# A change to a kernel

A Trainium2 kernel in Tile. Each change is traced through the code before it is run; then its result is given, and at the end why.

## The inputs

From the reference program:

~~~python
kernel_name = 'mk_rec_standalone_d1_rec_9f20fc'
def setup_inputs(seed: int = 0):
    np.random.seed(seed)
    _w = jnp.asarray
    def _rec_inputs():
        import jax
        import jax.numpy as jnp
        _rk = jax.random.key(seed)
        r_sparse_embedding = -9.29491e-06 + 0.100016 * jax.random.normal(jax.random.fold_in(_rk, 1), (1024, 39, 64), jnp.float32)
        return r_sparse_embedding
    r_sparse_embedding = _rec_inputs()
    def _L0_rec_setup():
        import jax, jax.numpy as jnp
        import numpy as np
        B, F, E = (2048, 39, 64)
        HID = [64, 64, 64]
        def _cin_layer(Xk, X0, W, b):
            O = W.shape[0]
            Hk, Fdim = (Xk.shape[1], X0.shape[1])
            Wr = W.reshape(O, Hk, Fdim)
            return jnp.einsum('bhe,bfe,ohf->boe', Xk, X0, Wr) + b[None, :, None]
        key = jax.random.key(seed)
        ks = jax.random.split(key, 10)
        x = jax.random.normal(ks[0], (B, F, E), dtype=jnp.float32) * 0.1
        in0, in12 = (F * F, F * HID[0])
        W0 = jax.random.normal(ks[1], (HID[0], in0), dtype=jnp.float32) * 0.02
        b0 = jnp.zeros((HID[0],), dtype=jnp.float32)
        W1 = jax.random.normal(ks[2], (HID[1], in12), dtype=jnp.float32) * 0.02
        b1 = jnp.zeros((HID[1],), dtype=jnp.float32)
        W2 = jax.random.normal(ks[3], (HID[2], in12), dtype=jnp.float32) * 0.02
        b2 = jnp.zeros((HID[2],), dtype=jnp.float32)
        fc_w = jax.random.normal(ks[4], (1, sum(HID)), dtype=jnp.float32) * 0.05
        fc_b = jnp.zeros((1,), dtype=jnp.float32)
        return {'sparse_embedding': x, 'W0': W0, 'b0': b0, 'W1': W1, 'b1': b1, 'W2': W2, 'b2': b2, 'fc_w': fc_w, 'fc_b': fc_b}
    _L0_rec_all = _L0_rec_setup()
    _L0_rec_in = {k: v for k, v in _L0_rec_all.items() if k in ('W0', 'b0', 'W1', 'b1', 'W2', 'b2', 'fc_w', 'fc_b', )}
    del _L0_rec_all
    return {
        "r_sparse_embedding": r_sparse_embedding,
        "L0_rec_W0": _L0_rec_in["W0"],
        "L0_rec_b0": _L0_rec_in["b0"],
        "L0_rec_W1": _L0_rec_in["W1"],
        "L0_rec_b1": _L0_rec_in["b1"],
        "L0_rec_W2": _L0_rec_in["W2"],
        "L0_rec_b2": _L0_rec_in["b2"],
        "L0_rec_fc_w": _L0_rec_in["fc_w"],
        "L0_rec_fc_b": _L0_rec_in["fc_b"],
    }
~~~

## The kernel

This version passes the check below. Parts that the changes do not touch are left out, as marked.

~~~python
from contextlib import ExitStack
from itertools import zip_longest
import concourse.bass as bass
import concourse.tile as tile
from concourse import mybir
from concourse._compat import with_exitstack
F32 = mybir.dt.float32
I32 = mybir.dt.int32
AF = mybir.ActivationFunctionType
ALU = mybir.AluOpType
AX = mybir.AxisListType
B, F, E, H = 1024, 39, 64, 64
FH = F * H
FT = F + 1
NG = 3
K = NG * F
NX = 128 - K
NT = 5
STEP = (0, 2, 2, 3, 1)
BASE = (0, 35, 11, 1, 17)
OFFSET = (0, 1, 3, 2, -1)
ONLY = 9
PAIRS = ((0, 1), (0, 2), (3, 1), (3, 2), (0, 4), (3, 4))
NPAIR = len(PAIRS)
SQUARE = 32
NCHUNK = NPAIR + 2
MM = 512
SUB = 1024
BLK = 2048
NA = 10
NQ = NA // 2
NW = 3
NF = F // NW
BB = BLK // E
SB = SUB // E
NBLK = B // BB
NTAB = 3
NY = 3
TILES = 4
ROWS = 128 // TILES
NPART = NBLK // 2
WHOLE = (0, 1, NPART - 1)
SHIFT = (0, 1, 2, 3, 7, 11, 15, 19)
NK, NG5 = 4, 5
REST = F - ROWS
LEFT = len(SHIFT)
RIGHT = LEFT + 1
NSLOT = RIGHT + NG5
ODD = NK * NG5 + NK
LINEAR = ODD + 1
NTURN = (LINEAR + TILES) // TILES
YB = B // 4
U_STEPS = ((10, -29), (20, -8), (23, -2), (25, -36), (28, 32))
V_STEPS = ((0, -3), (20, 6), (25, 33), (28, -35), (31, -39))
def label(i, row):
    if row < K:
        return (row % F + BASE[i] + STEP[i] * (row // F)) % F
    e = row - K
    if i == NT - 1 and e < ONLY:
        return F
    return 3 * e + (e >= ONLY) + (e > ONLY) + OFFSET[i]
def small_labels(r):
    u = 4 + r + 2 * min(r, 23) + sum(by for at, by in U_STEPS if r >= at)
    return u, u + sum(by for at, by in V_STEPS if r >= at)
def split(labels, taken):
    rows = []
    for row, ab in enumerate(labels):
        key = tuple(sorted(ab))
        if key not in taken:
            taken.add(key)
            rows.append((row, *ab))
    runs = []
    while rows:
        n = 1
        if len(rows) > 1:
            by = [y - x for x, y in zip(rows[0], rows[1])]
            kind = (rows[0][1] == rows[0][2], rows[0][2] == F)
            while (
                n < len(rows)
                and by[0] == 1
                and by[1] > 0
                and by[2] == (0 if kind[1] else by[1])
                and [y - x for x, y in zip(rows[n - 1], rows[n])] == by
                and (rows[n][1] == rows[n][2], rows[n][2] == F) == kind
            ):
                n += 1
        row, p, q = rows[0]
        runs.append((row, n, p, q, by[1] if n > 1 else 1, by[2] if n > 1 else 1))
        rows = rows[n:]
    return runs
_taken = set()
RUNS = [
    split([(label(i, row), label(k, row)) for row in range(128)], _taken) for i, k in PAIRS
]
RUNS.append(split([small_labels(r) for r in range(SQUARE)], _taken))
RUNS.append(split([(small_labels(r)[0], F) for r in range(SQUARE)], _taken))
assert _taken == {(a, b) for a in range(F) for b in range(a, FT)}
assert max(2 * s + b for s, b in zip(STEP, BASE)) <= F
@with_exitstack
def cin_kernel(ctx: ExitStack, tc: tile.TileContext, x, w0t, b0, w1, b1, w2, b2, fc_w, fc_b, out):
    nc = tc.nc
    PSUM = bass.MemoryType.PSUM
    DRAM = bass.MemoryType.DRAM
    const = ctx.enter_context(tc.tile_pool(name="const", bufs=1))
    dram = ctx.enter_context(tc.tile_pool(name="dram", bufs=1, space=DRAM))
    prods = ctx.enter_context(tc.tile_pool(name="prods", bufs=4))
    psum = ctx.enter_context(tc.tile_pool(name="psum", bufs=8, space=PSUM))
    ctx.enter_context(tc.manual_schedule())
    xv = x.rearrange("b f e -> f b e")
    xd = [dram.tile([2 * FT, BLK], F32, name=f"xd{k}") for k in range(NTAB)]
    xh = [dram.tile([F, SUB], F32, name=f"xh{k}") for k in range(2)]
    def bank(name):
        return psum.tile([128, MM], F32, name=name, tag="po")
    def load(n, engine=nc.sync):
        first = n % 2 * FT
        engine.dma_start(
            xd[n // 2 % NTAB][first : first + F].rearrange("f (b e) -> f b e", e=E),
            xv[:, n * BB : (n + 1) * BB, :],
        )
    def behind(work, product):
        if product is not None:
            info = mybir.DependencyInfo(mybir.DependencyClass.Sync, mybir.DependencyReason.DATA)
            tc.add_manual_dep(work.ins, product.ins.name, info, reason="one transfer per product")
    def gather_rows(dst, table, k, product=None):
        work = nc.gpsimd.indirect_dma_start(
            dst, None, table, bass.IndirectOffsetOnAxis(ap=lists[:, k : k + 1], axis=0)
        )
        behind(work, product)
    def issued():
        return nc.gpsimd.memset(flag, 0.0)
    def tiles_of(n):
        return rt[(n + (n // 2 == NPART - 1)) % 2]
    def roll(n, tiles=range(NT), product=None):
        for i in tiles:
            k = n % 2 * NT + i
            gather_rows(tiles_of(n)[:, i], xd[n // 2 % NTAB][: FT if k < NT else 2 * FT], k, product)
    def roll_small(n):
        table = xd[n // 2 % NTAB].rearrange("f (t c) -> (f t) c", c=SUB)
        for k, dst in enumerate((ut, vt)):
            gather_rows(dst[n // 2 % 2], table, 2 * NT + k)
    wa = const.tile([128, NCHUNK, 3 * H], F32, name="wa")
    columns = const.tile([128, 3], F32, name="columns")
    v2 = const.tile([128, 128], F32, name="v2")
    v2v = v2.rearrange("p (low s b) -> p low s b", s=2, b=32)
    twice = const.tile([128, H, 2], F32, name="twice")
    b2s = const.tile([H, 1], F32, name="b2s")
    b1s = const.tile([128, 1], F32, name="b1s")
    b0s = const.tile([128, 1], F32, name="b0s")
    fc0s = columns[:, 1:2]
    fcb = const.tile([NY * 32, 1], F32, name="fcb")
    wfin = const.tile([H + F, 1], F32, name="wfin")
    kfin = const.tile([NY * 32, 1], F32, name="kfin")
    lists = const.tile([128, 2 * NT + 2], I32, name="lists")
    seat = const.tile([128, 1], F32, name="seat")
    place = const.tile([128, 1], I32, name="place")
    narrow = const.tile([128, NSLOT], I32, name="narrow")
    shift_of = const.tile([128, NSLOT], F32, name="shift_of")
    rt = [const.tile([128, NT, BLK], F32, name=f"r{k}") for k in range(2)]
    ut = [const.tile([128, SUB], F32, name=f"u{k}") for k in range(2)]
    vt = [const.tile([128, SUB], F32, name=f"v{k}") for k in range(2)]
    flag = const.tile([1, 1], F32, name="flag")
    ones = const.tile([16, 2, 128], F32, name="ones")
    ones1 = const.tile([16, 2, 128], F32, name="ones1")
    both = const.tile([128, F * FT], F32, name="both")
    pairs = const.tile([128, NCHUNK, 128], F32, name="pairs")
    unit = const.tile([128, 128], F32, name="unit")
    signs = {}
    def product(n, c, cols=slice(0, BLK), p=None):
        if p is None:
            p = prods.tile([128, BLK], F32, name="p", tag="p")
        if c < NPAIR:
            i, k = PAIRS[c]
            r = tiles_of(n)
            done = nc.vector.tensor_tensor(p[:, cols], r[:, i, cols], r[:, k, cols], ALU.mult)
            if (n, c) in signs:
                behind(done, signs.pop((n, c)))
        else:
            nc.vector.tensor_tensor(p[:, 0:SUB], ut[n // 2 % 2], vt[n // 2 % 2], ALU.mult)
        return p
    prep = tc.tile_pool(name="prep", bufs=1)
    with prep as prep:
        w2s = prep.tile([128, FH // 2], F32, name="w2s")
        w1s = prep.tile([128, FH // 2], F32, name="w1s")
        w0s = prep.tile([NW * F, NF * H], F32, name="w0s")
        flat = prep.tile([128, 4, NA, 32], F32, name="flat")
        fcrow = prep.tile([1, 3 * H], F32, name="fcrow")
        fcrow2 = prep.tile([1, 2, H, 2], F32, name="fcrow2")
        fc2 = prep.tile([128, H], F32, name="fc2")
        warm = prep.tile([1, 1], F32, name="warm")
        apart = prep.tile([128, 128], I32, name="apart")
        shifts = prep.tile([128, 3, NT], F32, name="shifts")
        steps_at = prep.tile([128, 2, 5], F32, name="steps_at")
        steps_by = prep.tile([128, 2, 5], F32, name="steps_by")
        lane = prep.tile([128, 1], I32, name="lane")
        parity = prep.tile([128, 2], I32, name="parity")
        mask = prep.tile([128, 2], F32, name="mask")
# ... lines 197 to 200 left out
        nc.vector.memset(wfin[0:H], 1.0)
        nc.sync.dma_start(fcrow, fc_w)
        def load_half(k):
            nc.scalar.dma_start(
                xh[k].rearrange("f (b e) -> b f e", e=E), x[k * SB : (k + 1) * SB]
            )
# ... lines 207 to 212 left out
        nc.gpsimd.iota(apart, pattern=[[1, 128]], base=0, channel_multiplier=-1)
        nc.scalar.copy(warm, warm)
        nc.scalar.copy(
            pairs.rearrange("p c n -> p (c n)"),
            nc.const_aps.tensor(0.0, (128, NCHUNK * 128), F32),
        )
        pv = [bank("pv") for _ in range(2)]
# ... lines 220 to 222 left out
        small = bank("small")
        def spin(n=1, cols=MM // 2):
            for _ in range(n):
                nc.tensor.matmul(
                    idle[:, 0:cols],
                    nc.const_aps.tensor(1.0, (128, 128), F32),
                    nc.const_aps.tensor(1.0, (128, cols), F32),
                    start=True,
                    stop=True,
                )
        spin(3)
        spin(1, MM // 4)
        tmp = prep.tile([128, 16], F32, name="tmp")
        wide = prep.tile([128, 5, NT], F32, name="wide")
        fields_of = prep.tile([128, NT], F32, name="fields_of")
        used = [0]
        def new():
            used[0] += 1
            return tmp[:, used[0] - 1 : used[0]]
        def step(x, at, by, out=None):
            out = new() if out is None else out
            nc.vector.tensor_scalar(out, x, at, by, ALU.is_ge, ALU.mult)
            return out
        def fused(out, x, scalar, y, op0, op1):
            nc.vector.scalar_tensor_tensor(out, x, scalar, y, op0, op1)
        row, j, f0, late, v, extra = (new() for _ in range(6))
# ... lines 249 to 257 left out
        one = ones[0:1, 0, 0:1]
        def double(dst, src):
            for s in range(2):
                nc.gpsimd.tensor_copy(dst[:, :, s], src)
        def turn(dst, row):
            nc.tensor.matmul(dst, row, one, start=True, stop=True)
        def turn_row(h, at, row, k):
            turn(small[h : h + H, at : at + 1], row[:, k * H : k * H + H])
        def turn_twice(at, row, k):
            turn(small[:, at : at + 1], row[:, k].rearrange("p h s -> p (h s)"))
# ... lines 268 to 298 left out
        nc.vector.tensor_scalar(fc2[:, 0::32], mask, first, None, ALU.mult)
        def fill_ones(k, engine, src):
            engine.dma_start(xd[k][F::FT].rearrange("r (p c) -> p r c", c=128), src)
        fill_ones(0, nc.gpsimd, ones)
# ... lines 303 to 309 left out
        both_of = prep.tile([128, 2], F32, name="both_of")
        jumps = prep.tile([128, 2], F32, name="jumps")
# ... lines 312 to 317 left out
        for k, cols in enumerate(halves):
# ... lines 319 to 325 left out
        blocks = prep.tile([128, 2, 320], F32, name="blocks")
# ... lines 327 to 339 left out
        def turn_w0(k):
            n = min(128, NF * H - k * 128)
            nc.tensor.transpose(
                pw[k // 4][0:n, k % 4 * NW * F : (k % 4 + 1) * NW * F],
                w0s[:, k * 128 : k * 128 + n],
                unit[0 : NW * F, 0 : NW * F],
            )
# ... lines 347 to 358 left out
        def spread_v2(u, lo, n):
            rows = slice(H * u, H * u + H)
            nc.tensor.matmul(
                pv[u][:, 0:n],
                twice[rows].rearrange("p h s -> p (h s)"),
                column[rows, lo : lo + n],
                start=True,
                stop=True,
            )
# ... lines 368 to 371 left out
        for u, at, low, lo, n in ((0, 0, 1, 0, 20), (1, 0, 1, 20, 12), (1, 12, 0, 0, 7)):
# ... lines 373 to 433 left out
        first = [prods.tile([128, BLK], F32, name="p", tag="p") for _ in range(3)]
    def weight_rows(c, some=slice(None)):
        for at, n, a, b, sa, sb in RUNS[c][some]:
            out = pairs[:, c, at : at + n]
            def diagonal(p, q, sp, sq):
                at, by = p * FT + q, sp * FT + sq
                return both[:, at : at + by * (n - 1) + 1 : by]
            if b == F or a == b:
                nc.scalar.copy(out, diagonal(a, b, sa, sb))
            else:
                nc.vector.tensor_tensor(
                    out, diagonal(a, b, sa, sb), diagonal(b, a, sb, sa), ALU.add
                )
    def spread(c):
        for n in (SQUARE, 2 * SQUARE):
            nc.scalar.copy(pairs[:, c, n : 2 * n], pairs[:, c, 0:n])
    turned = []
    def weight_turn(c):
        place = len(turned) % 4 * 128
        if not place:
            tr = bank("tr")
        else:
            tr = turned[-1]
        turned.append(tr)
        nc.tensor.transpose(tr[:, place : place + 128], pairs[:, c], unit)
        nc.scalar.copy(wa[:, c, 0 : 2 * H], tr[:, place : place + 2 * H])
        nc.scalar.copy(wa[:, c, 2 * H :], tr[:, place : place + H])
    work = ctx.enter_context(tc.tile_pool(name="work", bufs=2))
    late = ctx.enter_context(tc.tile_pool(name="late", bufs=1))
    ready = ctx.enter_context(tc.tile_pool(name="ready", bufs=4))
    wc = late.tile([128, NTURN, 2 * H], F32, name="wc")
    wn = late.tile([128, TILES, NTURN, 2 * H], F32, name="wn")
    slot_of = late.tile([128, NSLOT], F32, name="slot_of")
    wrap_of = late.tile([128, NSLOT], F32, name="wrap_of")
    lane_of = late.tile([128, 1], I32, name="lane_of")
    scratch = late.tile([128, 4], F32, name="scratch")
    sums = const.tile([H + F, B], F32, name="sums")
    po, g = {}, {}
    def open_block(n):
        if n not in po:
            po[n] = [bank("po") for _ in range(BLK // MM)]
    def multiply(n, c, p, quarters=range(BLK // MM)):
        open_block(n)
        for m in quarters:
            side = m % 2 * H
            nc.tensor.matmul(
                po[n][m],
                wa[:, c, side : side + 2 * H],
                p[:, bass.ts(m, MM)],
                start=n % 2 == 0 and c == 0,
                stop=n % 2 == 1 and c == NPAIR - 1,
            )
    def join(n, p):
        open_block(n + 1)
        def tiles(t, side):
            rows = slice(SQUARE * t, SQUARE * t + SQUARE)
            return rows, po[n + t // 2][2 * t % 4 + side]
        for side in range(2):
            for t in range(4):
                for half in range(2):
                    rows, dst = tiles(t, side)
                    at = (side + half) * H
                    nc.tensor.matmul(
                        dst[half * H : half * H + H],
                        wa[rows, NPAIR, at : at + H],
                        p[rows, bass.ts(side, MM)],
                        start=t >= 2,
                        stop=t < 2 and half == side,
                    )
        for t in range(4):
            for side in range(2):
                rows, dst = tiles(t, side)
                half = (1 - side) * H
                nc.tensor.matmul(
                    dst[half : half + H],
                    wa[rows, NPAIR + 1, H : 2 * H],
                    ut[n // 2 % 2][rows, bass.ts(side, MM)],
                    start=False,
                    stop=t < 2,
                )
    flat_pairs = pairs.rearrange("p c n -> p (c n)")
    def slot_lists():
        i, k, last, back = (scratch[:, m : m + 1] for m in range(4))
        found = []
        def due(do, *args):
            found.append(lambda: do(*args))
        scalar, tensor = nc.vector.tensor_scalar, nc.vector.tensor_tensor
        fused = nc.vector.scalar_tensor_tensor
        due(scalar, lane_of, place, ROWS - 1, None, ALU.bitwise_and)
        due(nc.vector.tensor_copy, i, lane_of)
        due(scalar, k, i, float(REST), None, ALU.is_ge)
        for m in (2, 3):
            due(fused, k, i, float(m * REST), k, ALU.is_ge, ALU.add)
        due(scalar, last, i, float(4 * REST), None, ALU.is_ge)
        due(tensor, k, k, last, ALU.add)
        due(scalar, slot_of, shift_of, i, None, ALU.add)
        due(scalar, back, k, -float(REST), None, ALU.mult)
        due(fused, back, last, -float(F - REST + 3), back, ALU.mult, ALU.add)
        left, right = slot_of[:, LEFT:RIGHT], slot_of[:, RIGHT:]
        due(fused, left, k, 1.0 - REST, left, ALU.mult, ALU.add)
        due(scalar, right, right, back, None, ALU.add)
        due(scalar, wrap_of, slot_of, float(F), -float(F), ALU.is_ge, ALU.mult)
        due(tensor, slot_of, slot_of, wrap_of, ALU.add)
        due(fused, left, last, float(F), left, ALU.mult, ALU.max)
        due(scalar, narrow, slot_of, 2.0, seat, ALU.mult, ALU.add)
        return found
    def cells(a, b, *steps):
        one = both[:, a * FT + b : a * FT + b + 1]
        return bass.AP(one.tensor, one.offset, [list(one.ap[0]), *(list(s) for s in steps)])
    def part_rows():
        def add(out, a, b, *steps):
            return lambda: nc.vector.tensor_tensor(
                out,
                cells(a, b, *((da * FT + db, n) for da, db, n in steps)),
                cells(b, a, *((db * FT + da, n) for da, db, n in steps)),
                ALU.add,
            )
        def copy(out, a, b, *steps):
            return lambda: nc.scalar.copy(
                out, cells(a, b, *((da * FT + db, n) for da, db, n in steps))
            )
        found = []
        for j in range(NG5):
            out = flat_pairs[:, NK * j * ROWS : NK * (j + 1) * ROWS].rearrange(
                "p (k i) -> p k i", i=ROWS
            )
            b = SHIFT[NK - 1 + j]
            n = NK if j else NK - 1
            wrap = min(ROWS, F - b)
            found.append(add(out[:, 0:n, 0:wrap], 0, b, (1, 0, n), (1, 1, wrap)))
            if wrap < ROWS:
                found.append(add(out[:, 0:n, wrap:], wrap, 0, (1, 0, n), (1, 1, ROWS - wrap)))
            if not j:
                found.append(copy(out[:, n], b, b, (1, 1, ROWS)))
        out = flat_pairs[:, NK * NG5 * ROWS : LINEAR * ROWS].rearrange("p (j i) -> p j i", i=ROWS)
        for k in range(NK):
            at = REST * k
            runs = [(0, REST - k), (REST - k, REST)] if k else [(0, REST)]
            for lo, hi in runs:
                a = (ROWS + k + lo) % F
                found.append(
                    add(out[:, 1:, at + lo : at + hi], a, lo, (0, NK, NG5 - 1), (1, 1, hi - lo))
                )
        edge = F - ROWS - SHIFT[NK - 1]
        rest = out[:, 0, 0 : NK * REST].rearrange("p (k t) -> p k t", t=REST)
        n = NK - 1
        found.append(add(rest[:, 0:n, 0:edge], ROWS, F - edge, (1, 0, n), (1, 1, edge)))
        for k in range(n):
            ends = sorted({edge, max(edge, REST - k), REST})
            for lo, hi in zip(ends, ends[1:]):
                found.append(
                    add(rest[:, k, lo:hi], (ROWS + k + lo) % F, lo - edge, (1, 1, hi - lo))
                )
        found.append(copy(rest[:, n, 0:edge], F - edge, F - edge, (1, 1, edge)))
        found.append(copy(rest[:, n, edge:], 0, 0, (1, 1, REST - edge)))
        found.append(copy(out[:, :, NK * REST :], 0, F, (NK, 0, NG5), (1, 0, ROWS - NK * REST)))
        n = NG5 * (ROWS - NK * REST)
        at = LINEAR * ROWS + n - SHIFT[NK]
        found.append(copy(flat_pairs[:, at : at + F - n], n, F, (1, 0, F - n)))
        zeros = flat_pairs[:, LINEAR * ROWS : at]
        found.append(
            lambda: nc.scalar.copy(
                zeros, nc.const_aps.tensor(0.0, (128, zeros.shape[1]), F32)
            )
        )
        return found
    def part_turns():
        turned = both[:, 0 : NTURN * 128]
        nc.vector.transpose(turned, flat_pairs[:, 0 : NTURN * 128])
        turned = turned.rearrange("p (q u i) -> p q u i", u=TILES, i=ROWS)
        quads = [slice(ROWS * u, ROWS * u + ROWS) for u in range(TILES)]
        def copy(dst, src):
            return lambda: nc.scalar.copy(dst, src)
        for u in range(TILES):
            for a in range(TILES):
                yield copy(wc[quads[u], :, quads[a]], turned[quads[a], :, u])
            for s in range(TILES):
                if s != u:
                    yield copy(wn[quads[s], u], wc[quads[u]])
    def slot(k, j):
        alone = {6: ut[0], 7: vt[0], LEFT: ut[1], RIGHT + NK: vt[1]}
        if j in alone:
            return alone[j]
        at = j if j < 6 else 6 + j - RIGHT
        return rt[k % 2].rearrange("p i c -> p (i c)")[:, bass.ts(at, SUB)]
    def slots(k, first, n, side):
        at = 0 if first == 0 else 6
        wide = rt[k % 2].rearrange("p i c -> p (i c)")[:, at * SUB : (at + n) * SUB]
        return wide.rearrange("p (k c) -> p k c", c=SUB)[:, :, bass.ts(side, MM)]
    def gather_slots(k, *which, product=None):
        table = xd[k % NTAB].rearrange("f (t c) -> (f t) c", c=SUB)
        for j in which:
            work = nc.gpsimd.indirect_dma_start(
                slot(k, j),
                None,
                table,
                bass.IndirectOffsetOnAxis(ap=narrow[:, j : j + 1], axis=0),
            )
            behind(work, product)
    def part_product(k, group, side):
        p = prods.tile([128, BLK], F32, name="p", tag="p")
        if group == "odd":
            done = nc.vector.tensor_tensor(
                p[:, 0:SUB], slot(k, LEFT), slot(k, RIGHT + NK), ALU.mult
            )
            return p, [(ODD, 0), (ODD, 1)], done
        one = NK - 1 + group if group < NG5 else LEFT
        many = 0 if group < NG5 else RIGHT
        done = nc.vector.tensor_tensor(
            p.rearrange("p (k c) -> p k c", k=NK),
            slots(k, many, NK, side),
            slot(k, one)[:, bass.ts(side, MM)].unsqueeze(1).to_broadcast([128, NK, MM]),
            ALU.mult,
        )
        return p, [(NK * group + j, side) for j in range(NK)], done
    opened = set()
    def open_part(k, side):
        if 2 * k + side not in po:
            po[2 * k + side] = [bank("po") for _ in range(TILES)]
    def weights(c, s):
        q, u = c // TILES, c % TILES
        rows = slice(ROWS * s, ROWS * s + ROWS)
        return wc[rows, q] if s == u else wn[rows, u, q]
    def part_multiply(k, units, p, last):
        for u, (c, side) in enumerate(units):
            open_part(k, side)
            begin = (k, side) not in opened
            opened.add((k, side))
            for s in range(TILES):
                rows = slice(ROWS * s, ROWS * s + ROWS)
                for half in range(2):
                    kind = (s + side + half) % 2 * H
                    nc.tensor.matmul(
                        po[2 * k + side][s][half * H : half * H + H],
                        weights(c, s)[:, kind : kind + H],
                        p[rows, bass.ts(u, MM)],
                        start=begin,
                        stop=last and u == len(units) - 1,
                    )
    def part_linear(k):
        for s in range(TILES):
            rows = slice(ROWS * s, ROWS * s + ROWS)
            for side in range(2):
                half = (1 - (s + side) % 2) * H
                nc.tensor.matmul(
                    po[2 * k + side][s][half : half + H],
                    weights(LINEAR, s)[:, H : 2 * H],
                    slot(k, NK)[rows, bass.ts(side, MM)],
                    start=False,
                    stop=False,
                )
    def part_fields(k):
        for side in range(2):
            for b in range(2):
                if side:
                    gt = ready.tile([H + F, SUB], F32, name="g", tag="g")
# ... lines 690 to 697 left out
    def part_finish(k, side):
        z = [work.tile([128, MM], F32, name="z", tag="z") for _ in range(2)]
        then = [
            finish_bank(2 * k + side, s, (s + side) % 2, z[s // 2], g[k, side, s // 2], s % 2)
            for s in range(TILES)
        ]
        for do in then:
            do()
    def part_sum(k, side, b, half):
        first = 2 * k * BB + b * BB + (2 * half + side) * (MM // E)
        for e in range(MM // E):
            cell = g[k, side, b][:, half * MM + e * E : half * MM + (e + 1) * E]
            nc.scalar.activation(
                cell, cell, AF.Identity, accum_out=sums[:, first + e : first + e + 1]
            )
    def fields(n):
        g[n] = []
        for m in range(BLK // SUB):
            gt = ready.tile([H + F, SUB], F32, name="g", tag="g")
            nc.scalar.copy(gt[H : H + F], tiles_of(n)[0:F, 0, bass.ts(m, SUB)])
            g[n].append(gt)
    def finish_bank(n, m, odd, z, gt, place):
        one, other = slice(odd * H, odd * H + H), slice(H - odd * H, 2 * H - odd * H)
        nc.scalar.activation(z[one], po[n][m][other], AF.Identity, bias=fc0s[other])
        at = bass.ts(place, MM)
        return lambda: nc.vector.scalar_tensor_tensor(
            gt[0:H, at], po[n][m][one], b0s[one], z[one], ALU.add, ALU.mult
        )
    def finish(n, sum_too=True):
        z = [work.tile([128, MM], F32, name="z", tag="z") for _ in range(BLK // SUB)]
        then = [
            finish_bank(n, m, m % 2, z[m // 2], g[n][m // 2], m % 2) for m in range(BLK // MM)
        ]
        def join_up(k):
            for m in (2 * k, 2 * k + 1):
                then[m]()
        parts = [lambda: join_up(0), lambda: join_up(1)]
        if sum_too:
            parts += [lambda: sum_up(n, 0), lambda: sum_up(n, 1)]
        return parts
    def sum_up(n, m):
        b_at = n * BB + m * SB
        nc.vector.tensor_reduce(
            sums[:, b_at : b_at + SB],
            g[n][m].rearrange("p (b e) -> p b e", e=E),
            AX.X,
            ALU.add,
        )
    def finish_quarter(n, m):
        z = work.tile([128, MM], F32, name="z", tag="z")
        finish_bank(n, m, m % 2, z, g[n][m // 2], m % 2)()
        b_at = n * BB + m * MM // E
        nc.vector.tensor_reduce(
            sums[:, b_at : b_at + MM // E],
            g[n][m // 2][:, bass.ts(m % 2, MM)].rearrange("p (b e) -> p b e", e=E),
            AX.X,
            ALU.add,
        )
    def last_weights(pk):
        for low, at, n in ((1, 0, 32), (0, 32, F - 32)):
            nc.tensor.matmul(
                pk[at : at + n, 0:1], v2v[:, low, 0, 0:n], b1s, start=True, stop=True
            )
        fc1 = v2v[:, 0, 0, F - 32 : FT - 32]
        total = pk[0 : NY * 32, 1:2]
        nc.tensor.matmul(total, b1s.to_broadcast([128, NY * 32]), fc1, start=True, stop=False)
        nc.tensor.matmul(
            total, b2s.to_broadcast([H, NY * 32]), columns[0:H, 2:3], start=False, stop=True
        )
        nc.scalar.copy(wfin[H : H + F], pk[0:F, 0:1])
        nc.scalar.activation(kfin, total, AF.Identity, bias=fcb, scale=float(E))
    AHEAD = 4
    TAIL = 2
    def whole_steps(k):
        n = 2 * k
        return [(n, c) for c in range(NPAIR + 1)] + [(n + 1, c) for c in range(NPAIR)]
    PART = (
        *((0, 0), (1, 0), (0, 1), (1, 1), (2, 0), (2, 1), (3, 0), (3, 1), ("odd", 0)),
        *((4, 0), (5, 0), (4, 1), (5, 1)),
    )
    steps = []
    for k in range(NPART):
        steps += whole_steps(k) if k in WHOLE else [(k, *t) for t in PART]
    over = {at: s[0] for at, s in enumerate(steps) if len(s) == 2 and s[1] == NPAIR - s[0] % 2}
    where = {s: at for at, s in enumerate(steps)}
    spare = [flat_pairs[0 : H + F], both[0 : H + F, 0:SUB]]
    NEXT = (
        *((j,) for j in (*range(6), RIGHT, 6, RIGHT + NK, RIGHT + 1)),
        *((RIGHT + 2, RIGHT + 3), (7,), (LEFT,)),
    )
    PACED = (4, 5)
    first_part = WHOLE[-2] + 1
    last_part = WHOLE[-1] - 1
    p = {}
    for k, (n, c) in enumerate(steps[:3]):
        p[n, c] = first[k]
        if not k:
            weight_rows(c)
        if not k:
            weight_turn(c)
            spin()
        if k < 2:
            for m in range(2):
                product(n, c, slice(m * MM, (m + 1) * MM), p[n, c])
                if not m:
                    weight_rows(steps[k + 1][1])
        else:
            product(n, c, halves[0], p[n, c])
    nc.scalar.copy(columns[0:H, 1:3], small[0:H, 1:3])
    nc.scalar.copy(fc0s[H:128], small[H:128, 1:2])
    for at, (n, c) in enumerate(steps[:3]):
        if at < 2:
            weight_rows(steps[3][1], slice(6 * at, 6 + 6 * at))
        product(n, c, halves[1], p[n, c])
    weight_rows(steps[4][1])
# ... lines 813 to 821 left out
    sums_due = []
    rows_due = []
    ends = []
    rolls_due = []
    turns_due = []
    def whole_step(at, n, c):
        if at == NPAIR - 2:
            nc.scalar.copy(ones1, ones)
            fill_ones(1, nc.sync, ones1)
            for k in (2, 3):
                load(k)
        if (n, c) in ((0, NPAIR - 1), (2, 0)):
            load(2 * n + 4 - n // 2 * 2)
            load(2 * n + 5 - n // 2 * 2)
        quarters = range(BLK // MM)
        if at < 3:
            quarters = quarters[2:]
        if at < NPAIR and at > 1:
            multiply(n, c, p[n, c], quarters[:1])
            weight_turn(steps[at + 1][1])
            quarters = quarters[1:]
            if at == NPAIR - 1:
                multiply(n, c, p[n, c], quarters[:2])
                weight_turn(NPAIR + 1)
                quarters = quarters[2:]
        if (n, c) == (1, 4):
            assert not rows_due
            turns_due.extend(part_turns())
        if c == NPAIR:
            join(n, p.pop((n, c)))
            if n == 2:
                gather_slots(first_part, LEFT, RIGHT + NK, 7, *range(RIGHT, RIGHT + NK))
        else:
            multiply(n, c, p.pop((n, c)), quarters)
        if not at:
            fields(0)
        if at == NPAIR - 2:
            weight_rows(NPAIR + 1)
            for k in (NPAIR, NPAIR + 1):
                spread(k)
        if at == NK:
            for pair in zip_longest(slot_lists(), part_rows()):
                rows_due.extend(do for do in pair if do)
    def part_step(k, group, side):
        step = k, group, side
        tail = group == NG5
        part_multiply(k, units_of.pop(step), p.pop(step), tail)
        if (group, side) == (0, 1):
            part_linear(k)
        if tail:
            part_finish(k, side)
            sums_due.extend((k, side, b, half) for b in range(2) for half in range(2))
    def first_slots():
        for j in range(7):
            gather_slots(first_part, j)
            if 3 <= j < 6:
                signs[3, j - 1] = issued()
    def make(at):
        step = steps[at]
        if len(step) == 2:
            n, c = step
            if NK < at <= NPAIR:
                weight_rows(c)
            p[n, c] = product(n, c)
            if c == NPAIR - 1 and n < 2:
                rolls_due.append(lambda: roll(n + 2))
                if not n:
                    rolls_due.append(lambda: roll_small(2))
            if (n, c) == (2, NPAIR - 1):
                rolls_due.append(first_slots)
            return
        p[step], units_of[step], done = part_product(*step)
        k, at = step[0], PART.index(step[1:])
        if (k, at) in signs:
            behind(done, signs.pop((k, at)))
        if k < last_part:
            gather_slots(k + 1, *NEXT[at], product=done)
            if at + 1 in PACED:
                signs[k, at + 1] = issued()
        elif at < NT:
            roll(2 * NPART - 2, (at,), done)
        elif at == len(PART) - 1:
            roll(2 * NPART - 1)
            roll_small(2 * NPART - 2)
    for at, step in enumerate(steps[:-TAIL]):
        if len(step) == 2:
            whole_step(at, *step)
        else:
            part_step(*step)
        joint = at in over and len(steps[at + 1]) == 3
        if joint:
            for do in finish(over[at], False):
                do()
            sums_due.extend((over[at], m) for m in range(2))
        if at - 1 in over and len(step) == 2:
            fields(over[at - 1] + 1)
            ends.extend(finish(over[at - 1]))
        for do in rows_due[:12]:
            do()
        del rows_due[:12]
        for do in turns_due[:2]:
            do()
        del turns_due[:2]
        if at + AHEAD < len(steps):
            make(at + AHEAD)
        for do in ends[:1]:
            do()
        del ends[:1]
        while at > NK and rolls_due:
            rolls_due.pop(0)()
        if joint:
            room = 0
        elif len(step) == 2:
            room = 1 if sums_due and len(sums_due[0]) == 2 else 2
        else:
            room = PART.index(step[1:]) < 2 * TILES
        for due in sums_due[:room]:
            sums_due.pop(0)
            if len(due) == 2:
                sum_up(*due)
            else:
                part_sum(*due)
            if not sums_due and len(step) == 2:
                fields(step[0])
        if len(step) == 3 and step[1:] == (2, 1):
            part_fields(step[0])
        k = step[0] if len(step) == 3 else step[0] // 2
        if len(step) == 3 and step[1:] == (2, 1) and k + 2 < NPART:
            load(2 * k + 4)
            load(2 * k + 5)
    for m in range(BLK // MM):
        for n, c in steps[-TAIL:]:
# ... lines 954 to 956 left out
    y = const.tile([NY * 32, YB], F32, name="y")
    yl = const.tile([1, YB], F32, name="yl")
    outv = out.rearrange("(t b) o -> t (b o)", b=YB)
    done = YB - MM // E
    py = bank("py")
    for t in range(NY):
        nc.tensor.matmul(
            py[32 * t : 32 * t + 32, 0:YB],
            wfin.to_broadcast([H + F, 32]),
# ... lines 966 to 969 left out
    nc.scalar.activation(y, py[0 : NY * 32, 0:YB], AF.Identity, bias=kfin)
    nc.sync.dma_start(outv[0:NY], y[0 : NY * 32 : 32])
    for lo, hi in ((0, done), (done, YB)):
        py = bank("py")[0:1, 0 : hi - lo]
        nc.tensor.matmul(
            py, wfin, sums[:, NY * YB + lo : NY * YB + hi], start=True, stop=True
        )
# ... lines 977 to 991 left out
):
    import numpy as np
    import concourse.bacc as bacc
    from concourse.bass_utils import run_bass_kernel_spmd
    ins = {
        "x": r_sparse_embedding,
# ... lines 998 to 1008 left out
    for name, a in ins.items():
        a = np.ascontiguousarray(a)
        arrays[f"in_{name}"] = a
        args.append(
            nc.dram_tensor(f"in_{name}", a.shape, mybir.dt.from_np(a.dtype), kind="ExternalInput").ap()
        )
    args.append(nc.dram_tensor("out_y", (B, 1), F32, kind="ExternalOutput").ap())
# ... lines 1016 to 1020 left out
~~~

## The check

Each version is built for the chip and then run in the instruction-level simulator with its race detector on. The run must end, and the outputs must be finite and agree with the reference within bounds. A version can fail by a data race, a semaphore race, a deadlock, NaN or inf, wrong values, a read of memory that it has not written, or a refusal by the build. The simulator fills memory that was never written with NaN and refuses most reads of bytes that still belong to an earlier tile. Tile gives a tile its slot at its first write; tiles of one tag take their slots in the order in which the code first writes them, while other ready work may be reordered; a deadlock over slots is found when the kernel is built.

## Change 1, to the kernel above

~~~diff
--- before.py
+++ after.py
@@ -1,5 +1,4 @@
 from contextlib import ExitStack
-from itertools import zip_longest
 import concourse.bass as bass
 import concourse.tile as tile
 from concourse import mybir
@@ -39,7 +38,7 @@
 TILES = 4
 ROWS = 128 // TILES
 NPART = NBLK // 2
-WHOLE = (0, 1, NPART - 1)
+WHOLE = (0, NPART - 1)
 SHIFT = (0, 1, 2, 3, 7, 11, 15, 19)
 NK, NG5 = 4, 5
 REST = F - ROWS
@@ -129,7 +128,7 @@
     def issued():
         return nc.gpsimd.memset(flag, 0.0)
     def tiles_of(n):
-        return rt[(n + (n // 2 == NPART - 1)) % 2]
+        return rt[n % 2]
     def roll(n, tiles=range(NT), product=None):
         for i in tiles:
             k = n % 2 * NT + i
@@ -171,9 +170,7 @@
         if c < NPAIR:
             i, k = PAIRS[c]
             r = tiles_of(n)
-            done = nc.vector.tensor_tensor(p[:, cols], r[:, i, cols], r[:, k, cols], ALU.mult)
-            if (n, c) in signs:
-                behind(done, signs.pop((n, c)))
+            nc.vector.tensor_tensor(p[:, cols], r[:, i, cols], r[:, k, cols], ALU.mult)
         else:
             nc.vector.tensor_tensor(p[:, 0:SUB], ut[n // 2 % 2], vt[n // 2 % 2], ALU.mult)
         return p
@@ -512,6 +509,7 @@
                     stop=t < 2,
                 )
     flat_pairs = pairs.rearrange("p c n -> p (c n)")
+    few = late.tile([128, NTURN * 128], F32, name="few")
     def slot_lists():
         i, k, last, back = (scratch[:, m : m + 1] for m in range(4))
         found = []
@@ -554,7 +552,7 @@
             )
         found = []
         for j in range(NG5):
-            out = flat_pairs[:, NK * j * ROWS : NK * (j + 1) * ROWS].rearrange(
+            out = few[:, NK * j * ROWS : NK * (j + 1) * ROWS].rearrange(
                 "p (k i) -> p k i", i=ROWS
             )
             b = SHIFT[NK - 1 + j]
@@ -565,7 +563,7 @@
                 found.append(add(out[:, 0:n, wrap:], wrap, 0, (1, 0, n), (1, 1, ROWS - wrap)))
             if not j:
                 found.append(copy(out[:, n], b, b, (1, 1, ROWS)))
-        out = flat_pairs[:, NK * NG5 * ROWS : LINEAR * ROWS].rearrange("p (j i) -> p j i", i=ROWS)
+        out = few[:, NK * NG5 * ROWS : LINEAR * ROWS].rearrange("p (j i) -> p j i", i=ROWS)
         for k in range(NK):
             at = REST * k
             runs = [(0, REST - k), (REST - k, REST)] if k else [(0, REST)]
@@ -589,8 +587,8 @@
         found.append(copy(out[:, :, NK * REST :], 0, F, (NK, 0, NG5), (1, 0, ROWS - NK * REST)))
         n = NG5 * (ROWS - NK * REST)
         at = LINEAR * ROWS + n - SHIFT[NK]
-        found.append(copy(flat_pairs[:, at : at + F - n], n, F, (1, 0, F - n)))
-        zeros = flat_pairs[:, LINEAR * ROWS : at]
+        found.append(copy(few[:, at : at + F - n], n, F, (1, 0, F - n)))
+        zeros = few[:, LINEAR * ROWS : at]
         found.append(
             lambda: nc.scalar.copy(
                 zeros, nc.const_aps.tensor(0.0, (128, zeros.shape[1]), F32)
@@ -599,26 +597,36 @@
         return found
     def part_turns():
         turned = both[:, 0 : NTURN * 128]
-        nc.vector.transpose(turned, flat_pairs[:, 0 : NTURN * 128])
+        nc.vector.transpose(turned, few)
         turned = turned.rearrange("p (q u i) -> p q u i", u=TILES, i=ROWS)
         quads = [slice(ROWS * u, ROWS * u + ROWS) for u in range(TILES)]
         def copy(dst, src):
             return lambda: nc.scalar.copy(dst, src)
-        for u in range(TILES):
-            for a in range(TILES):
-                yield copy(wc[quads[u], :, quads[a]], turned[quads[a], :, u])
+        def others(u, qs):
             for s in range(TILES):
                 if s != u:
-                    yield copy(wn[quads[s], u], wc[quads[u]])
+                    yield wn[quads[s], u, qs], wc[quads[u], qs]
+        def spread(qs):
+            for u in range(TILES):
+                for dst, src in others(u, qs):
+                    nc.sync.dma_start(dst, src)
+        for qs in (slice(0, 2), slice(2, NTURN)):
+            for u in range(TILES):
+                for a in range(TILES):
+                    yield copy(wc[quads[u], qs, quads[a]], turned[quads[a], qs, u])
+                if not qs.start:
+                    for dst, src in others(u, qs):
+                        yield copy(dst, src)
+        yield lambda: spread(qs)
     def slot(k, j):
         alone = {6: ut[0], 7: vt[0], LEFT: ut[1], RIGHT + NK: vt[1]}
         if j in alone:
             return alone[j]
         at = j if j < 6 else 6 + j - RIGHT
-        return rt[k % 2].rearrange("p i c -> p (i c)")[:, bass.ts(at, SUB)]
+        return rt[(k + 1) % 2].rearrange("p i c -> p (i c)")[:, bass.ts(at, SUB)]
     def slots(k, first, n, side):
         at = 0 if first == 0 else 6
-        wide = rt[k % 2].rearrange("p i c -> p (i c)")[:, at * SUB : (at + n) * SUB]
+        wide = rt[(k + 1) % 2].rearrange("p i c -> p (i c)")[:, at * SUB : (at + n) * SUB]
         return wide.rearrange("p (k c) -> p k c", c=SUB)[:, :, bass.ts(side, MM)]
     def gather_slots(k, *which, product=None):
         table = xd[k % NTAB].rearrange("f (t c) -> (f t) c", c=SUB)
@@ -786,6 +794,7 @@
         *((RIGHT + 2, RIGHT + 3), (7,), (LEFT,)),
     )
     PACED = (4, 5)
+    ROOM = {2: 14, 3: 20, 4: 14, 5: 30}
     first_part = WHOLE[-2] + 1
     last_part = WHOLE[-1] - 1
     p = {}
@@ -830,9 +839,9 @@
             fill_ones(1, nc.sync, ones1)
             for k in (2, 3):
                 load(k)
-        if (n, c) in ((0, NPAIR - 1), (2, 0)):
-            load(2 * n + 4 - n // 2 * 2)
-            load(2 * n + 5 - n // 2 * 2)
+        if (n, c) == (0, NPAIR - 1):
+            for k in (4, 5):
+                load(k)
         quarters = range(BLK // MM)
         if at < 3:
             quarters = quarters[2:]
@@ -844,13 +853,13 @@
                 multiply(n, c, p[n, c], quarters[:2])
                 weight_turn(NPAIR + 1)
                 quarters = quarters[2:]
-        if (n, c) == (1, 4):
+        if (n, c) == (0, NPAIR):
             assert not rows_due
             turns_due.extend(part_turns())
         if c == NPAIR:
             join(n, p.pop((n, c)))
-            if n == 2:
-                gather_slots(first_part, LEFT, RIGHT + NK, 7, *range(RIGHT, RIGHT + NK))
+            if not n:
+                gather_slots(first_part, 6, LEFT, RIGHT + NK, 7, *range(RIGHT, RIGHT + NK))
         else:
             multiply(n, c, p.pop((n, c)), quarters)
         if not at:
@@ -859,9 +868,9 @@
             weight_rows(NPAIR + 1)
             for k in (NPAIR, NPAIR + 1):
                 spread(k)
-        if at == NK:
-            for pair in zip_longest(slot_lists(), part_rows()):
-                rows_due.extend(do for do in pair if do)
+        if at == 2:
+            rows_due.extend(slot_lists())
+            rows_due.extend(part_rows())
     def part_step(k, group, side):
         step = k, group, side
         tail = group == NG5
@@ -871,11 +880,6 @@
         if tail:
             part_finish(k, side)
             sums_due.extend((k, side, b, half) for b in range(2) for half in range(2))
-    def first_slots():
-        for j in range(7):
-            gather_slots(first_part, j)
-            if 3 <= j < 6:
-                signs[3, j - 1] = issued()
     def make(at):
         step = steps[at]
         if len(step) == 2:
@@ -883,12 +887,8 @@
             if NK < at <= NPAIR:
                 weight_rows(c)
             p[n, c] = product(n, c)
-            if c == NPAIR - 1 and n < 2:
-                rolls_due.append(lambda: roll(n + 2))
-                if not n:
-                    rolls_due.append(lambda: roll_small(2))
-            if (n, c) == (2, NPAIR - 1):
-                rolls_due.append(first_slots)
+            if (n, c) == (0, NPAIR - 1):
+                rolls_due.append(lambda: gather_slots(first_part, *range(6)))
             return
         p[step], units_of[step], done = part_product(*step)
         k, at = step[0], PART.index(step[1:])
@@ -916,18 +916,19 @@
         if at - 1 in over and len(step) == 2:
             fields(over[at - 1] + 1)
             ends.extend(finish(over[at - 1]))
-        for do in rows_due[:12]:
+        room = ROOM.get(at, 0)
+        for do in rows_due[:room]:
             do()
-        del rows_due[:12]
-        for do in turns_due[:2]:
+        del rows_due[:room]
+        for do in turns_due[:6]:
             do()
-        del turns_due[:2]
+        del turns_due[:6]
         if at + AHEAD < len(steps):
             make(at + AHEAD)
         for do in ends[:1]:
             do()
         del ends[:1]
-        while at > NK and rolls_due:
+        while at >= NK and rolls_due:
             rolls_due.pop(0)()
         if joint:
             room = 0
~~~

### Trace

**Step 1. The diff in order.**
- The import of `zip_longest` goes, and so does its only printed use.
- `WHOLE = (0, NPART - 1)`: pair 1 becomes a part pair, so `first_part` is 1 and `last_part` stays 14.
- `tiles_of` and `slot`/`slots` swap parity over `rt[0]` and `rt[1]`.
- `product` loses its `signs` dependency, and `first_slots` goes.
- A new tile `few` `[128, NTURN * 128]` F32 in pool `late` replaces `flat_pairs` in `part_rows` and `part_turns`.
- `part_turns` copies `wc`/`wn` in two ranges of q, with the second spread of `wn` by sync DMA.
- `ROOM` paces `rows_due`, which is filled at `at == 2`; turns drain six per step; rolls drain from `at >= NK`.
- Loads and slot gathers of the first part move into blocks 0 and 1.

**Step 2. Step numbering.** `BB` = 32, `NBLK` = 32, `NPART` = 16. Pair 0 gives 7 + 6 = 13 whole steps, at 0 to 12; part 1 starts at 13. `over` holds 6 for block 0 and 12 for block 1. At 12 the next step has three elements, so `joint` runs `finish(1, False)` before part 1 opens its banks at 13. The four banks of block 0 were evacuated through `ends` at 7 and 8. No PSUM slot cycle appears.

**Step 3. Does the row queue empty in time?** `slot_lists` holds 16 items: seven up to the last `k` update, then `slot_of`, two for `back`, `left`, `right`, `wrap_of`, `slot_of`, `left`, `narrow`. `part_rows` holds 9 (j loop), 7 (k loop), 1 + 5 (edge), and 2 + 1 + 1 + 1 copies, so 27. Total 43. `ROOM` drains 14 at step 2, 20 at step 3 and the last 9 at step 4. `assert not rows_due` at `(0, NPAIR)`, step 6, holds. `narrow` is item 16, drained at step 3.

**Step 4. Is the first gather after its inputs?** `make` reaches step 5 during `at` = 1 and queues `gather_slots(first_part, *range(6))`. `while at >= NK and rolls_due` releases it at 4, after `narrow` and after `load(2)`, `load(3)` and `fill_ones(1, ...)` in the same step's `whole_step`. `xd[1]` is thus named as written before it is read. The destination is `rt[(1 + 1) % 2]` = `rt[0]`. Its block 0 readers were traced earlier: product (0,5) at 1, `fields(0)` at 0. Tile's access tracking orders the overwrite after them. Slots 6, 7, `LEFT` and the rest follow `join(0)` at step 6, which reads `ut[0]`; slots 6 to 9 of `RIGHT` stay in `rt[0]`, while block 1 uses `rt[1]`. Closed.

**Step 5. Middle and final parity.** Part 2 fills `rt[1]`, whose last block 1 product is made at 8, before part 1's first `make` at 9. Part 14 uses `rt[1]`; `roll(30)` goes to `rt[0]`, free after part 13, and `roll(31)` to `rt[1]` at the last product of part 14. `tiles_of(30)` and `tiles_of(31)` read those same tiles. `roll_small(30)` fills `ut[1]`, `vt[1]`, and block 30's join reads index 15 % 2 = 1. The parity is consistent. The body of `part_fields` is partly left out and is not judged.

**Step 6. Are the weights ready for part 1?** Turns number 16 + 12 + 16 + 1 = 45. Six a step from step 6 give 42 through step 12; the remaining three run at 13, after `part_step` there. Step 13 uses c 0 to 3, q = 0, from the first 28 items, done at 10. Step 14 uses q = 1, the same range. Step 15 adds `part_linear`, c = 25, q = 6, after the DMA spread of step 13. The late-bound `qs` in `lambda: spread(qs)` is `slice(2, NTURN)`, the intended range. `both` is overwritten by the transpose at 6, after the last `weight_rows` at 4. Order holds, and DMA between SBUF partitions is legal here.

**Step 7. Space.** `few` adds 7 × 512 = 3584 bytes a partition. The large tiles of const, prods, work, ready and late come to roughly 195 KiB with it, against about 208 KiB usable by the Trainium skill's SBUF page. That is outside 5 KiB of the limit.

**Step 8. Who writes every byte of `few` before its first read?** `ODD` = 24, `LINEAR` = 25, `NTURN` = 29 // 4 = 7, so `few` has 896 columns.
- The j loop writes `NK * j * ROWS` onward: 0 to 640. For j = 0, three adds and the copy `out[:, n]` fill four groups; for j = 2, `wrap` = 28 and the second add fills 28 to 32.
- The view `few[:, NK * NG5 * ROWS : LINEAR * ROWS]` covers 640 to 800. `out[:, 1:]` fills columns 0 to 28 of four groups; `rest` fills group 0 (edge 4, ends up to 7); `out[:, :, NK * REST :]` fills 28 to 32 of all five.
- n = 5 × 4 = 20, so `at` = 800 + 20 − 7 = 813. The copy writes 813 to 832, and `zeros` writes 800 to 813.

Nothing writes columns 832 to 896. The name is new, so no earlier line writes it either.

**Step 9. Is that tail read?** `nc.vector.transpose(turned, few)` takes the whole tile, all 896 columns. In the version before, `flat_pairs[:, 832:896]` lay in chunk 6 of `pairs`, filled by the zero copy of `pairs` and by `spread(NPAIR)`, so the same transpose read finite values. Now it reads 64 columns on 128 partitions that the kernel never wrote under this tile. The bytes are either NaN fill or remains of a released `prep` tile; either way the read lies outside what was written.

**Step 10. Does the value matter downstream?** The tail becomes `turned` at q = 6, u = 2 and 3. `copy(wc[quads[u], qs, quads[a]], turned[quads[a], qs, u])` reads it on into `wc`, and the DMA into `wn`. `weights(c, s)` goes only to c = 25, q = 6, u = 1, so no matmul takes these weights. The output would stay finite, yet the read itself is not conditional on any schedule.

**Step 11. Weighing.** Ordering, slots, banks and pacing close in steps 2 to 7. The read of step 9 happens on every schedule, at step 6, before the part path starts. NaN carried into `wc` is its consequence and comes later. The forecast is a refusal at the vector transpose for reading memory never written; the residual chance of passing rests on that tail never reaching a result.

Verdict before the run: it reads memory that it has not written, or goes out of bounds (chance of passing: 10 in 100).

### Result

The version read memory that it had not written, or went out of bounds.

~~~text
RuntimeError: Attempt to read data for sbuf tensor few_369 (id: 64) accessed memory that's partially uninitialized
~~~

## Trying a fix

Steps 8 and 9 found it: `few_369` is the tile `few`, and its uninitialized part is columns 832 to 896, read by `nc.vector.transpose(turned, few)`. A repair must write them first; a zero copy queued in `part_rows` keeps the whole-tile transpose and the copies unchanged.

~~~diff
--- before.py
+++ after.py
@@ -590,4 +590,10 @@
         found.append(copy(few[:, at : at + F - n], n, F, (1, 0, F - n)))
         zeros = few[:, LINEAR * ROWS : at]
+        tail = few[:, (LINEAR + 1) * ROWS :]
+        found.append(
+            lambda: nc.scalar.copy(
+                tail, nc.const_aps.tensor(0.0, (128, tail.shape[1]), F32)
+            )
+        )
         found.append(
             lambda: nc.scalar.copy(
~~~

The new copy starts at 26 × 32 = 832 and fills the last 64 columns, so the transpose finds all 896 written. The row queue grows from 43 to 44 items; `ROOM` allows 14 + 20 + 14 by step 4, so it is empty before step 6 and the assertion holds. No tile is added. The residual risk is a later fault that the refusal hid, perhaps in the left-out body of `part_fields` or in the DMA spread. Chance of passing: 85 in 100.

The patched version passed the check.

The run confirms that the unwritten tail was the fault and that the queue of 44 items empties before the assertion; the patched version was not run on a chip. The patch writes the bytes before the read, at the price of one scalar copy. No result uses them, so it changes no result and only makes the check quiet. "A repair must write them first" is too strong: a transpose narrowed to the first 832 columns would not read them either. The forecast's doubt about `part_fields` rested on left-out lines.

## Why change 1 failed

The rule that decides the case comes from the message and the check: every byte that a vector transpose reads must have been written, even where no result uses it. Before the change the transpose read `flat_pairs`, whose tail lay in chunk 6 of `pairs`; the initial zero copy and `spread(NPAIR)` had written it.

A chip would likely not be harmed (not run): the Trainium skill's VectorE page says the transpose works on separate 32×32 blocks, so the tail reaches only q = 6, u = 2 and 3, and no product uses a weight index above `LINEAR`, q = 6, u = 1.

The trace in hindsight. Steps 8 and 9 decided it. Some details are false. Step 1: "move into blocks 0 and 1"; the loads of blocks 2 to 5 stay where they stood, at step 4 and at `(0, NPAIR - 1)`, the first gathers are released at step 4 and the others follow the join of block 0, so all lie in block 0. Also in step 1, `tiles_of` swaps parity only for the last pair; blocks 0 and 1 keep their tiles. Step 7's total holds: the printed tiles of those pools, with `y` and `yl`, come to about 195 KiB a partition, which is more than 5 KiB under 208 KiB. Step 8: "three adds"; for j = 0 one add covers three groups, as step 3's count of 9 assumes. The recounts of 43 rows, 45 turns and 813 hold. The result settles that the simulator refuses the read itself, before any use, and the pass of the patched version supports the closures of steps 2 to 7 in the simulator. The body of `part_fields` was partly left out, as step 5 said.

To carry over. When a buffer that was filled whole is replaced by a new tile, add up the columns its writers cover against the range of its widest read, including padding that no result uses.
